# A change to a kernel

A Trainium2 kernel in Tile. Each change is traced through the code before it is run; then its result is given, and at the end why.

## The inputs

From the reference program:

~~~python
kernel_name = 'mk_sandwich_d1_jaxref_r4_d6f964'
~~~

The reference program's inputs, by name, type and shape:

~~~text
L0_attn_x: float32 [4, 1024, 256]
L0_attn_ln1_g: float32 [256]
L0_attn_ln1_b: float32 [256]
L0_attn_wq: float32 [256, 256]
L0_attn_wk: float32 [256, 256]
L0_attn_wv: float32 [256, 256]
L0_attn_wo: float32 [256, 256]
L0_attn_bo: float32 [256]
L0_attn_ln2_g: float32 [256]
L0_attn_ln2_b: float32 [256]
L0_attn_w_ff1: float32 [256, 1024]
L0_attn_b_ff1: float32 [1024]
L0_attn_w_ff2: float32 [1024, 256]
L0_attn_b_ff2: float32 [256]
L0_attn_w_d: float32 [256, 256]
L0_attn_b_d: float32 [256]
L0_ffn_norm_w: float32 [256]
L0_ffn_w1: float32 [1024, 256]
L0_ffn_w3: float32 [1024, 256]
L0_ffn_w2: float32 [256, 1024]
L0_ffn_gate_w: float32 [8, 256]
L0_ffn_a1: float32 [8, 16, 256]
L0_ffn_b1: float32 [8, 1024, 16]
L0_ffn_a3: float32 [8, 16, 256]
L0_ffn_b3: float32 [8, 1024, 16]
L0_ffn_a2: float32 [8, 16, 1024]
L0_ffn_b2: float32 [8, 256, 16]
~~~

## The kernel

This version passes the check below. Parts that the changes do not touch are left out, as marked.

~~~python
from contextlib import ExitStack
import concourse.bass as bass
import concourse.tile as tile
from concourse import mybir
from concourse.masks import make_identity, make_upper_triangular
from concourse._compat import with_exitstack
F32 = mybir.dt.float32
U32 = mybir.dt.uint32
I32 = mybir.dt.int32
AF = mybir.ActivationFunctionType
ALU = mybir.AluOpType
AX = mybir.AxisListType
P = 128
D = 256
DC = D // P
HEADS, DH = 4, 64
FF = 1024
FC = FF // P
E, R = 8, 16
SCALING = 2.0
DX = D + E
QK_SCALE = DH ** -0.25
NB, NTOK = 4, 1024
TB = 4
HT = TB // 2
BLK = TB * P
BPB = NTOK // BLK
NBLK = NB * BPB
GROUPS = ((0, 1), (5, 7), (2, 4), (3, 6))
CHIP = [e for g in GROUPS for e in g]
STRIP = E * R // len(GROUPS)
HALF = P // 2
CLASSES = ((0, 2), (0, 3), (1, 2), (1, 3), (0, 1), (2, 3))
SHARE = 80
WARM = 16
CODE = (0.0, 1.0, 3.0, 7.0)
KINDS = [CODE[a] + CODE[b] for a, b in (*CLASSES, (0, 0), (2, 2), (1, 1), (3, 3))]
NK = len(KINDS)
NQ = len(CLASSES) + 2
HB = BLK // 2
FIRST = [BLK * (1 + c) for c in range(len(CLASSES))] + [0, HB]
BEHIND = [r + BLK for r in FIRST[:-2]] + [HB, BLK]
REST = BLK * (1 + len(CLASSES))
ROWS = REST + NBLK * BLK + P
RW = 263
R_LO, R_HI, R_W, R_ID, R_SC, R_SH, R_LM = range(D, D + 7)
ORDER = (("H", 0, 5, None), *(("F", FIRST[c], 7, g) for c, g in enumerate(CLASSES)),
         ("G", REST, 7, None))
V_LN1G, V_LN1B, V_LN2G, V_LN2B, V_BFF2, V_NORM, V_BFF1 = 0, 2, 4, 6, 8, 10, 12
@with_exitstack
def sandwich_kernel(
    ctx: ExitStack,
    tc: tile.TileContext,
    x: bass.AP,
    vecs: bass.AP,
    wqv: bass.AP,
    wk: bass.AP,
    wo: bass.AP,
    bo: bass.AP,
    wff1: bass.AP,
    wff2: bass.AP,
    wd: bass.AP,
    bd: bass.AP,
    a13: bass.AP,
    gate: bass.AP,
    w1: bass.AP,
    w3: bass.AP,
    b1: bass.AP,
    b3: bass.AP,
    a2: bass.AP,
    w2: bass.AP,
    b2: bass.AP,
    out: bass.AP,
):
    nc = tc.nc
    PSUM = bass.MemoryType.PSUM
    wp = ctx.enter_context(tc.tile_pool(name="wp", bufs=1))
    sm = ctx.enter_context(tc.tile_pool(name="sm", bufs=2))
    xp = ctx.enter_context(tc.tile_pool(name="xp", bufs=2))
    zp = ctx.enter_context(tc.tile_pool(name="zp", bufs=2))
    sp = ctx.enter_context(tc.tile_pool(name="sp", bufs=2))
    bp = ctx.enter_context(tc.tile_pool(name="bp", bufs=1))
    x1p = ctx.enter_context(tc.tile_pool(name="x1p", bufs=2))
    gp = ctx.enter_context(tc.tile_pool(name="gp", bufs=4))
    qp = ctx.enter_context(tc.tile_pool(name="qp", bufs=2))
    mp1 = ctx.enter_context(tc.tile_pool(name="mp1", bufs=1))
    mp2 = ctx.enter_context(tc.tile_pool(name="mp2", bufs=2))
    ps = ctx.enter_context(tc.tile_pool(name="ps", bufs=2, space=PSUM))
    phh = ctx.enter_context(tc.tile_pool(name="phh", bufs=1, space=PSUM))
    pyy = ctx.enter_context(tc.tile_pool(name="pyy", bufs=1, space=PSUM))
    dr = ctx.enter_context(tc.tile_pool(name="dr", bufs=1, space=bass.MemoryType.DRAM))
    rows = dr.tile([ROWS, RW], F32, tag="rows", name="rows")
    kept = dr.tile([NBLK * BLK, RW], F32, tag="kept", name="kept")
    lines = dr.tile([NBLK + 1, 3, BLK], F32, tag="lines", name="lines")
    ident = wp.tile([P, P], F32, tag="ident", name="ident")
    make_identity(nc, ident)
    ones = wp.tile([P, P], F32, tag="ones", name="ones")
    nc.gpsimd.memset(ones, 1.0)
    neghalf = wp.tile([P, 2 * TB], F32, tag="neghalf", name="neghalf")
    nc.gpsimd.memset(neghalf, -0.5)
    eidx = mp2.tile([P, E, R], F32, tag="m0", name="eidx")
    for e in range(E):
        nc.gpsimd.memset(eidx[:, e, :], float(e))
    eidx_f = eidx.rearrange("p e r -> p (e r)")
    before = wp.tile([P, P], F32, tag="before", name="before")
    make_upper_triangular(nc, before, 1.0, diag=False)
    floors = wp.tile([P, TB, 2, 3], F32, tag="floors", name="floors")
    steps = wp.tile([P, TB, 2, 3], F32, tag="steps", name="steps")
    for g in range(3):
        nc.gpsimd.memset(floors[:, :, :, g], float(2 * g + 2))
        nc.gpsimd.memset(steps[:, :, :, g], CODE[g + 1] - CODE[g])
    kinds = wp.tile([P, TB, NK], F32, tag="kinds", name="kinds")
    for c in range(NK):
        nc.gpsimd.memset(kinds[:, :, c], KINDS[c])
    behind = wp.tile([P, TB, NQ], F32, tag="behind", name="behind")
    starts = wp.tile([P, TB, 2], F32, tag="starts", name="starts")
    for c in range(NQ):
        nc.gpsimd.memset(behind[:, :, c], float(BEHIND[c]))
    for c in range(2):
        nc.gpsimd.memset(starts[:, :, c], float(FIRST[4 + c]))
    count = sm.tile([P, TB + 1, NK], F32, tag="count", name="count")
    for c in range(NK):
        nc.gpsimd.memset(count[:, 0, c : c + 1], float(
            FIRST[c] if c < 4 else FIRST[c] - SHARE if c < 6
            else FIRST[c] - FIRST[c - 2] + SHARE if c < 8 else 0))
    short = wp.tile([P, NQ], F32, tag="short", name="short")
    nc.gpsimd.memset(short, 0.0)
    flank = wp.tile([P, 2], F32, tag="flank", name="flank")
    for k in range(4):
        for c in range(2):
            nc.gpsimd.memset(flank[k * STRIP : (k + 1) * STRIP, c : c + 1],
                             ((-1.0, 1.0), (1.0, 0.0))[k % 2][c])
    cbds = []
    for c in range(DC):
        t = wp.tile([P, P], F32, tag=f"cbd{c}", name=f"cbd{c}")
        nc.gpsimd.memset(t, 0.0)
        cbds.append(t)
    xts, zs = {}, {}
    def tokens(ap, i):
        return ap[i * BLK : (i + 1) * BLK, :].rearrange("(p t) d -> p t d", t=TB)
    def load_z(i):
        if i in (2, 3):
            zs[i] = sp.tile([P, TB, RW], F32, tag="row", name=f"z_{i}")[:, :, 0:D]
        else:
            zs[i] = zp.tile([P, TB, D], F32, tag="z", name=f"z_{i}")
        if i > 1:
            nc.sync.dma_start(out=zs[i], in_=tokens(x, i))
            return
        for t, eng in ((0, nc.sync), (HT, nc.scalar)):
            eng.dma_start(out=zs[i][:, t : t + HT, :], in_=tokens(x, i)[:, t : t + HT, :])
    def load_w(eng, src, shape, name, pattern=None, **kw):
        t = wp.tile(shape, F32, tag=name, name=name)
        eng.dma_start(out=t, in_=src.rearrange(pattern, **kw) if pattern else src)
        return t
    def load_ranks(src, name):
        t = wp.tile([P, src.shape[-1]], F32, tag=name, name=name)
        for e in range(E):
            to = CHIP.index(e) * R
            nc.sync.dma_start(out=t[to : to + R, :], in_=src[e * R : (e + 1) * R, :])
        return t
    load_z(0)
    vec = load_w(nc.sync, vecs, [P, 20], "vec")
    wqv_c = wqv.rearrange("(c p) f -> p c f", p=P)
    wq_raw = mp2.tile([P, DC, D], F32, tag="m1", name="wq_raw")
    nc.sync.dma_start(out=wq_raw, in_=wqv_c[:, :, 0:D])
    gate_s = load_w(nc.scalar, gate, [P, DC, E], "gate_s", "(c p) f -> p c f", p=P)
    wk_s = load_w(nc.scalar, wk, [P, DC, D], "wk_s", "(c p) f -> p c f", p=P)
    load_z(1)
    wv_s = wp.tile([P, DC, D], F32, tag="wv_s", name="wv_s")
    nc.scalar.dma_start(out=wv_s, in_=wqv_c[:, :, D : 2 * D])
    wo_s = load_w(nc.scalar, wo, [P, DC, D], "wo_s", "(c p) f -> p c f", p=P)
    bo_s = load_w(nc.scalar, bo.partition_broadcast(P), [P, D], "bo_s")
    wff2_s = mp1.tile([P, FC, D], F32, tag="actA", name="wff2_s")
    nc.sync.dma_start(out=wff2_s, in_=wff2.rearrange("(c p) f -> p c f", p=P))
    wd_s = wp.tile([P, DC, DX], F32, tag="wd_s", name="wd_s")
    nc.sync.dma_start(out=wd_s[:, :, 0:D], in_=wd.rearrange("(c p) f -> p c f", p=P))
    bd_s = wp.tile([P, DX], F32, tag="bd_s", name="bd_s")
    nc.sync.dma_start(out=bd_s[:, 0:D], in_=bd.partition_broadcast(P))
    load_z(2)
    wff1_s = load_w(nc.sync, wff1, [P, DC, FF], "wff1_s", "(c p) f -> p c f", p=P)
    load_z(3)
    w1_s = load_w(nc.sync, w1, [P, DC, FF], "w1_s", "(c p) f -> p c f", p=P)
    b1_s = load_ranks(b1, "b1_s")
    w3_s = load_w(nc.sync, w3, [P, DC, FF], "w3_s", "(c p) f -> p c f", p=P)
    b3_s = load_ranks(b3, "b3_s")
    w2_s = load_w(nc.sync, w2, [P, FC, D], "w2_s", "(c p) f -> p c f", p=P)
    b2_s = load_ranks(b2, "b2_s")
    held = []
    free = {"V": 0.0, "A": 0.0, "G": 0.0}
    pe, idle = [0.0], [0.0]
    homes = [(ps, "ps"), (ps, "ps"), (pyy, "py0"), (pyy, "py1"),
             *((phh, f"ph{k}{a}") for k in range(2) for a in range(2))]
    slots, last = [0.0] * len(homes), [0]
    def now():
        return pe[0] / 2400.0 + idle[0]
    def plan(engine, cost, after):
        free[engine] = max(free[engine], now(), after) + cost
        return free[engine] + 0.35
    def V(cost, after=0.0, locks=0):
        at = max(free["V"], now(), after)
        held[:] = [h for h in held if h[1] > now()]
        for begin, end in held:
            if locks and begin < at < end:
                after = at = end
                locks -= 1
        return plan("V", cost, after)
    table = ["exp"]
    def A(cost, after=0.0, of=None):
        if of and of != table[0]:
            table[0] = of
            cost += 1.3
        return plan("A", cost, after)
    def G(cost, after=0.0, holds=True):
        end = plan("G", cost, after)
        if holds:
            held.append((free["G"] - cost, free["G"]))
        return end
    later, at_end = [], {}
    def defer(key, after, cost, do):
        later.append((key, after, cost, do))
    def catch_up(key=None, soon=None, by=None):
        while later:
            if soon is not None and max(free["G"], later[0][1]) > soon:
                break
            if by is not None and max(free["G"], now(), later[0][1]) + later[0][2] > by + 0.3:
                break
            if key is not None and key not in [k for k, *_ in later]:
                break
            what, after, cost, do = later.pop(0)
            do()
            at_end[what] = G(cost, after)
    def calm():
        return free["V"] - 0.5
    def psum(name):
        last[0] = slots.index(min(slots))
        slots[last[0]] = 1e9
        pool, tag = homes[last[0]]
        return pool.tile([P, BLK], F32, tag=tag, name=name)
    def read_out(end, slot=None):
        slots[last[0] if slot is None else slot] = end
        return end
    def blk(shape, tag, name):
        return bp.tile(shape, F32, tag=tag, name=name)
    def small(shape, tag, name, bufs=None):
        return sm.tile(shape, F32, tag=tag, name=name, **({"bufs": bufs} if bufs else {}))
    def mm(out_, lhsT, rhs, start, stop, **kw):
        k, m = lhsT.shape[0], lhsT.shape[-1]
        part = "rows" if k < P else "columns" if m in (HALF, STRIP) else "all"
        pe[0] += 4 * max(rhs.shape[-1], 150) * (k if k < P else m if part != "all" else P) // P
        turn(part)
        nc.tensor.matmul(out_, lhsT=lhsT, rhs=rhs, start=start, stop=stop, **kw)
    array = ["all"]
    def turn(part):
        if part != array[0]:
            pe[0] += 900 if (array[0], part) == ("rows", "all") else 420
            array[0] = part
    def flip(out_, in_):
        turn("all")
        pe[0] += 2 * P
        nc.tensor.transpose(out_, in_, ident)
    def vcol(v, c):
        return vec[:, v + c : v + c + 1]
    def tiles(name, n=TB):
        return (small([P, n, 6], "st", f"st_{name}", 8),
                small([P, n, 2], f"mv{name[:2]}", f"mv_{name}", 6))
    def stats(t, st, mv, js, after=0.0, o=0):
        for j in js:
            nc.vector.bn_stats(out=st[:, j - o, :], in_=t[:, j, 0:D])
            nc.vector.bn_aggr(out=mv[:, j - o, :], in_=st[:, j - o, :])
            end = V(0.57, after)
        return end
    def rsqrt(mv, eps, name, after=0.0):
        n = mv.shape[1]
        a = small([P, n], "rsa", f"rsa_{name}", 8)
        r = small([P, n], "rs", f"rs_{name}", 8)
        nc.vector.tensor_scalar(a, mv[:, :, 1], eps, None, ALU.add)
        e = V(0.2, after, 1)
        catch_up(by=e)
        nc.gpsimd.tensor_tensor(r, a, neghalf[:, 0:n], ALU.pow)
        return a, r, G(1.1 if n == TB else 0.8, e)
    def rsqrt2(mv, eps, eps2, r, name, after=0.0):
        n = mv.shape[1]
        a = small([P, n], "r2a", f"r2a_{name}", 6)
        nc.vector.tensor_scalar(a, mv[:, :, 1], 1 + eps2, eps * eps2, ALU.mult, ALU.add)
        e = V(0.2, after, 1)
        catch_up(by=e)
        nc.gpsimd.tensor_tensor(r, a, neghalf[:, 0:n], ALU.pow)
        return G(1.1 if n == TB else 0.8, e)
    def less_mean(mv, r, name):
        m = small([P, mv.shape[1]], "lm", f"lm_{name}", 8)
        nc.vector.scalar_tensor_tensor(m, mv[:, :, 0], -1.0, r, ALU.mult, ALU.mult)
        return m, V(0.3, 0.0, 1)
    def normalize(dst, src, mv, r, lm, lm_end, who, o=0):
        ends = []
        for k, w in enumerate(who):
            j = o + k
            if w == "V":
                nc.vector.tensor_scalar(
                    dst[:, j, :], src[:, j, 0:D], mv[:, k, 0:1], r[:, k : k + 1],
                    ALU.subtract, ALU.mult,
                )
                ends.append(V(0.55, 0.0, 1))
            else:
                nc.scalar.activation(
                    dst[:, j, :], src[:, j, 0:D], AF.Identity, bias=lm[:, k : k + 1],
                    scale=r[:, k : k + 1],
                )
                ends.append(A(0.6, lm_end))
        return max(ends)
    def transposed(src, name, evacuate):
        for c in range(DC):
            pt = psum(f"pt_{name}_{c}")
            for j in range(TB):
                flip(pt[:, j * P : (j + 1) * P], src[:, j, c * P : (c + 1) * P])
            evacuate(c, pt)
            end = read_out(A(0.7, now() + 0.2))
            yield end if c == DC - 1 else 0.0
    wq_s = wp.tile([P, DC, DX], F32, tag="wq_s", name="wq_s")
    bq_s = wp.tile([P, DX], F32, tag="bq_s", name="bq_s")
    nc.gpsimd.memset(bq_s[:, D:DX], 0.0)
    wff2d_s = wp.tile([P, FC, DX], F32, tag="wff2d", name="wff2d")
    bff1_s = wp.tile([P, FC], F32, tag="bff1", name="bff1")
    def centred(dst, w, cols, name, cost):
        n = dst[0].shape[-1]
        pw = psum(name)
        for c in range(DC):
            mm(pw[:, 0:n], ones, w[:, c, cols], c == 0, c == DC - 1)
        for c in range(DC):
            nc.vector.scalar_tensor_tensor(
                dst[c], pw[:, 0:n], -1.0 / D, w[:, c, cols], ALU.mult, ALU.add
            )
            e = V(cost, now() + 0.2)
        return read_out(e)
    ARRIVE = {"z0": 3.3, "z1": 9.1, "wqv": 8.6, "wff2": 14.6, "z2": 15.0, "wff1": 18.0, "z3": 19.0, "x": 48.0}
    def prepare_q():
        yield ARRIVE["wqv"]
        for c in range(DC):
            nc.vector.tensor_scalar(gate_s[:, c, :], gate_s[:, c, :], vcol(V_NORM, c), None, ALU.mult)
            V(0.1)
        nc.scalar.activation(wq_s[:, 0, 0:D], wq_raw[:, 0, :], AF.Copy, scale=vcol(V_LN1G, 0))
        A(0.45)
        nc.vector.tensor_scalar(wq_s[:, 1, 0:D], wq_raw[:, 1, :], vcol(V_LN1G, 1), None, ALU.mult)
        V(0.41)
        centred([gate_s[:, c, :] for c in range(DC)], gate_s, slice(0, E), "pcg", 0.1)
        for g, (a, b) in enumerate(GROUPS):
            nc.vector.tensor_copy(
                wq_s[:, :, D + 2 * g : D + 2 * g + 2], gate_s[:, :, a : b + 1 : b - a]
            )
            V(0.1)
        yield lambda: 0 in heads
        pb = psum("pbq")
        for c in range(DC):
            mm(pb[:, 0:D], vcol(V_LN1B, c).to_broadcast([P, P]), wq_raw[:, c, :], c == 0, c == DC - 1)
        nc.vector.tensor_copy(bq_s[:, 0:D], pb[:, 0:D])
        read_out(V(0.4, now() + 0.2))
        nc.scalar.activation(wk_s[:, 0, :], wk_s[:, 0, :], AF.Copy, scale=vcol(V_LN1G, 0))
        A(0.45)
        nc.scalar.activation(wk_s[:, 1, :], wk_s[:, 1, :], AF.Copy, scale=vcol(V_LN1G, 1))
        A(0.45)
        yield 0.0
    def prepare_attn():
        yield ARRIVE["wqv"] + 1.0
        yield lambda: 0 in heads
        bv = small([P, DC], "bv", "bv", 1)
        pv = psum("pv")
        for v in range(DC):
            for c in range(DC):
                mm(pv[:, v : v + 1], wv_s[:, c, v * P : (v + 1) * P], vcol(V_LN1B, c),
                   c == 0, c == DC - 1)
        nc.vector.tensor_copy(bv, pv[:, 0:DC])
        yield read_out(V(0.15, now() + 0.2))
        pw = psum("pw")
        for v in range(DC):
            mm(pw[:, 0:D], bv[:, v : v + 1].to_broadcast([P, P]), wo_s[:, v, :], v == 0, v == DC - 1)
        nc.vector.tensor_tensor(bo_s, bo_s, pw[:, 0:D], ALU.add)
        nc.vector.tensor_scalar(bo_s, bo_s, 1.0 / HEADS, None, ALU.mult)
        read_out(V(0.8, now() + 0.2))
        for c in range(DC):
            nc.vector.tensor_scalar(wv_s[:, c, :], wv_s[:, c, :], vcol(V_LN1G, c), None, ALU.mult)
            V(0.41)
        yield 0.0
    a13_s = wp.tile([P, DC, 2 * P], F32, tag="a13_s", name="a13_s")
    a2_s = wp.tile([P, FC, P], F32, tag="a2_s", name="a2_s")
    eid = wp.tile([P, 1], F32, tag="eid", name="eid")
    eids = wp.tile([P, len(CLASSES)], F32, tag="eids", name="eids")
    def prepare_ranks():
        yield lambda: once.done and 1 in flipped
        pe_ = psum("peid")
        flip(pe_[:, 0:P], eidx_f)
        nc.vector.tensor_copy(eid, pe_[:, 0:1])
        read_out(V(0.15, now() + 0.2))
        for k, g in enumerate(CLASSES):
            for j in range(4):
                nc.gpsimd.memset(eids[j * STRIP : (j + 1) * STRIP, k : k + 1],
                                 2.0 * (g[j % 2] - j))
            G(0.3)
        nc.gpsimd.tensor_scalar(eids, eids, eid[:, 0:1], None, ALU.add)
        G(0.3)
        raw = mp1.tile([P, DC, 2 * P], F32, tag="actB", name="a13_raw")
        raw2 = mp1.tile([P, FC, P], F32, tag="actA", name="a2_raw")
        nc.sync.dma_start(out=raw, in_=a13.rearrange("(c p) f -> p c f", p=P))
        nc.sync.dma_start(out=raw2, in_=a2.rearrange("(c p) f -> p c f", p=P))
        yield now() + 8.0
        for t, r_, n in ((a13_s.rearrange("p c (a k) -> p (c a) k", a=2),
                          raw.rearrange("p c (a k) -> p (c a) k", a=2), 2 * DC), (a2_s, raw2, FC)):
            for g, (a, b) in enumerate(GROUPS):
                nc.scalar.copy(
                    t[:, :, g * STRIP : (g + 1) * STRIP].rearrange("p n (i r) -> p n i r", r=R),
                    r_.rearrange("p n (e r) -> p n e r", r=R)[:, :, a : b + 1 : b - a, :],
                )
                A(0.25 + n * STRIP / 1000.0)
            yield 0.0
    folded, sums_of = [], []
    def weight_sums():
        f = max(len(sums_of) - 1, 0)
        if not sums_of:
            pw = psum("pbf")
            sums_of.append((pw, last[0]))
        pw = sums_of[0][0]
        for c in range(DC):
            mm(pw[:, 2 * f : 2 * f + 2], wff1_s[:, c, f * P : (f + 1) * P],
               vec[:, V_LN2G + c : V_LN2B + c + 1 : V_LN2B - V_LN2G], c == 0, c == DC - 1)
        sums_of.append(f)
    def prepare_ff():
        yield ARRIVE["wff2"]
        wff2T = mp1.tile([P, DC, FF], F32, tag="actB", name="wff2T")
        for c in range(DC):
            for h in range(2):
                pt = psum(f"pwt_{c}_{h}")
                for j in range(4):
                    flip(pt[:, j * P : (j + 1) * P], wff2_s[:, h * 4 + j, c * P : (c + 1) * P])
                nc.scalar.copy(wff2T[:, c, h * BLK : (h + 1) * BLK], pt)
                e = read_out(A(0.6, now() + 0.2))
                yield 0.0
        wdT = mp2.tile([P, DC, D], F32, tag="m1", name="wdT")
        bdT = mp2.tile([P, D], F32, tag="wt", name="bdT")
        pt = psum("pwdt")
        for e_ in range(DC):
            for c in range(DC):
                flip(pt[:, e_ * D + c * P : e_ * D + (c + 1) * P], wd_s[:, c, e_ * P : (e_ + 1) * P])
        nc.scalar.copy(wdT.rearrange("p e d -> p (e d)"), pt)
        read_out(A(0.6, now() + 0.2))
        pt = psum("pbdt")
        for c in range(DC):
            flip(pt[:, c * P : (c + 1) * P], bd_s[:, c * P : (c + 1) * P])
        nc.scalar.copy(bdT, pt[:, 0:D])
        e = read_out(A(0.45, now() + 0.2))
        yield e
        pw = psum("pwdg")
        for e_ in range(DC):
            g = wq_s[:, e_, D:DX]
            for c in range(DC):
                mm(pw[:, c * E : (c + 1) * E], wdT[:, e_, c * P : (c + 1) * P], g,
                   e_ == 0 and c == 0, False, skip_group_check=True)
            mm(pw[:, DC * E : (DC + 1) * E], bdT[:, e_ * P : (e_ + 1) * P], g, False, e_ == DC - 1,
               skip_group_check=True)
        nc.vector.tensor_copy(
            wd_s[:, :, D:DX], pw[:, 0 : DC * E].rearrange("p (c e) -> p c e", e=E)
        )
        nc.vector.tensor_copy(bd_s[:, D:DX], pw[:, DC * E : (DC + 1) * E])
        yield read_out(V(0.25, now() + 0.2))
        for f in range(FC):
            pw = psum(f"pwd_{f}")
            for c in range(DC):
                mm(pw[:, 0:DX], wff2T[:, c, f * P : (f + 1) * P], wd_s[:, c, :], c == 0, c == DC - 1)
            nc.vector.tensor_copy(wff2d_s[:, f, :], pw[:, 0:DX])
            read_out(V(0.4, now() + 0.2))
            yield 0.0
        folded.append(True)
        pw = psum("pbd")
        for c in range(DC):
            mm(pw[:, 0:DX], vcol(V_BFF2, c).to_broadcast([P, P]), wd_s[:, c, :], c == 0, c == DC - 1)
        nc.vector.tensor_tensor(bd_s, bd_s, pw[:, 0:DX], ALU.add)
        read_out(V(0.4, now() + 0.2))
        yield 0.0
        yield lambda: len(sums_of) > FC
        pw, slot = sums_of[0]
        sums = pw[:, 0 : 2 * FC].rearrange("p (f k) -> p f k", k=2)
        less = small([P, FC], "lessff", "lessff", 1)
        nc.vector.tensor_scalar(less, sums[:, :, 0], -1.0 / D, None, ALU.mult)
        nc.vector.tensor_tensor(bff1_s, vec[:, V_BFF1 : V_BFF1 + FC], sums[:, :, 1], ALU.add)
        yield read_out(V(0.3, now() + 0.2), slot)
        for h in range(2):
            cols = slice(h * BLK, (h + 1) * BLK)
            pc = psum(f"pc1_{h}")
            for j in range(4):
                k = 4 * h + j
                flip(pc[:, j * P : (j + 1) * P], less[:, k : k + 1].to_broadcast([P, P]))
            for c in range(DC):
                nc.vector.scalar_tensor_tensor(
                    wff1_s[:, c, cols], wff1_s[:, c, cols], vcol(V_LN2G, c), pc, ALU.mult, ALU.add
                )
                e = V(0.69, now() + 0.2)
            read_out(e)
            yield 0.0
    rrs, qTs, norms, mixes, kmaxes, ksums, kzs, xgs = {}, {}, {}, {}, {}, {}, {}, {}
    keyed, summed, attended, stored = set(), set(), set(), {}
    zeds, heads = {}, set()
    def prelude(i):
        if i not in zs:
            load_z(i)
        z = zs[i]
        yield now() + 2.5 if i > 3 else ARRIVE[f"z{i}"]
        st, mv = tiles(f"in{i}")
        for js in ((0, 1), (2, 3)):
            yield lambda: i < 2 or free["V"] < now() + 0.5
            stats(z, st, mv, js)
        rr = rrs[i] = small([P, TB], "rr", f"rr_x{i}", 3)
        if 0 < i < 4:
            lm = small([P, TB], "lm", f"lm_z{i}", 8)
            nc.vector.tensor_scalar(lm, mv[:, :, 0], -1.0, None, ALU.mult)
            V(0.15)
            rsqrt2(mv, 1e-5, 1e-5, rr, f"x{i}")
            nc.gpsimd.tensor_tensor(lm, lm, rr, ALU.mult)
            e = G(0.5)
            norms[i] = mv
            yield lambda: 0 in heads if i == 1 else now() > e and free["A"] < now() + 1.5
            zeds[i] = normalize(z, z, mv, rr, lm, e, "AAAA")
        else:
            yield rsqrt2(mv, 1e-5, 1e-5, rr, f"x{i}")
            norms[i] = mv
            yield lambda: i < 4 or i - 2 in summed
            lm, e = less_mean(mv, rr, f"z{i}")
            zeds[i] = normalize(z, z, mv, rr, lm, e, "VAVA")
    def front(i):
        b, h = divmod(i, BPB)
        def new(what, shape):
            pool, tag = {
                1: {"hT": (bp, "h2T"), "q": (mp1, "copy"), "k0": (gp, "g"), "k1": (gp, "g")},
                0: {},
            }.get(i if i < 2 else 3 if i == 2 else i % 2 * 3, {
                "hT": (mp2, "u0"), "q": (mp2, "tT"), "k0": (mp2, "act0"), "k1": (mp2, "act1"),
            }).get(what, (bp, what))
            return pool.tile(shape, F32, tag=tag, name=f"{what}_{i}")
        yield lambda: i in zeds
        z = zs[i]
        yield zeds[i]
        hT = new("hT", [P, DC, BLK])
        def to_h(c, pt):
            nc.scalar.copy(hT[:, c, :], pt)
        for he in transposed(z, f"h{i}", to_h):
            yield 0.0
        heads.add(i)
        yield he
        yield lambda: zeroth.done
        q = new("q", [P, TB, DX])
        qsum = small([P, TB, HEADS], "qsum", f"qsum_{i}")
        q16 = q[:, :, 0:D].rearrange("p t (h d) -> p t h d", h=HEADS)
        for jj in range(0, TB, 2):
            for j in (jj, jj + 1):
                pq = psum(f"pq_{i}_{j}")
                for c in range(DC):
                    mm(pq[:, 0:DX], hT[:, c, j * P : (j + 1) * P], wq_s[:, c, :], c == 0, c == DC - 1)
                nc.vector.tensor_tensor(q[:, j, :], pq[:, 0:DX], bq_s, ALU.add)
                read_out(V(0.42, now() + 0.2))
                if i in (2, 3):
                    weight_sums()
                if j == jj:
                    yield 0.0
            qmax = small([P, 2, HEADS], "qmax", f"qmax_{i}_{jj}", 3)
            qs = q16[:, jj : jj + 2]
            nc.vector.tensor_reduce(qmax, qs, AX.X, ALU.max)
            nc.vector.tensor_tensor(
                qs, qs, qmax.unsqueeze(3).to_broadcast([P, 2, HEADS, DH]), ALU.subtract
            )
            qe = V(1.35)
            nc.scalar.activation(q[:, jj : jj + 2, 0:D], q[:, jj : jj + 2, 0:D], AF.Exp, scale=QK_SCALE)
            qe = A(0.6, qe, "exp")
            yield 0.0
        wide = small([P, TB], "wide", f"wide_{i}")
        nc.vector.reciprocal(wide, rrs[i])
        yield lambda: i < 6 or 2 * i - 11 in turned
        xgs[i] = small([P, TB, E], "xg", f"xg_{i}", 6)
        nc.vector.tensor_tensor(
            xgs[i], q[:, :, D:DX], wide.unsqueeze(2).to_broadcast([P, TB, E]), ALU.mult
        )
        V(0.3, 0.0, 1)
        if h == 0:
            kmaxes[b] = small([P, DC, BPB], "kmax", f"kmax_{b}", 3)
        kmax = kmaxes[b]
        ks = []
        for c in range(DC):
            k = new(f"k{c}", [P, BLK])
            ks.append(k)
            pk = psum(f"pk_{i}_{c}")
            for cc in range(DC):
                mm(pk, wk_s[:, cc, c * P : (c + 1) * P], hT[:, cc, :], cc == 0, cc == DC - 1)
            nc.vector.tensor_reduce(kmax[:, c, h : h + 1], pk, AX.X, ALU.max)
            nc.scalar.copy(k, pk)
            read_out(max(V(0.7, now() + 0.2), A(0.6, now() + 0.2)))
            if c == DC - 1:
                keyed.add(i)
            yield 0.0
        yield lambda: h == 0 or b in ksums
        kbias = small([P, DC], "kbias", f"kbias_{i}", 4)
        if h == 0:
            nc.vector.tensor_scalar(kbias, kmax[:, :, 0], -QK_SCALE, None, ALU.mult)
        else:
            nc.vector.tensor_reduce(kbias, kmax, AX.X, ALU.max)
            nc.vector.tensor_scalar(kbias, kbias, -QK_SCALE, None, ALU.mult)
        kb = V(0.3)
        ksum = small([P, DC], "ksum", f"ksum_{i}", 4)
        for c in range(DC):
            nc.scalar.activation(
                ks[c], ks[c], AF.Exp, bias=kbias[:, c : c + 1], scale=QK_SCALE,
                accum_out=ksum[:, c : c + 1],
            )
            ke = A(0.7, kb, "exp")
        if h == 0:
            ksums[b] = (kbias, ksum)
        else:
            kbias0, ksum0 = ksums[b]
            less = small([P, DC], "less", f"less_{b}")
            nc.vector.tensor_tensor(less, kbias, kbias0, ALU.subtract)
            nc.scalar.activation(less, less, AF.Exp)
            e = A(0.2, V(0.15), "exp")
            yield max(e, ke)
            nc.vector.tensor_tensor(ksum0, ksum0, less, ALU.mult)
            nc.vector.tensor_tensor(ksum, ksum, ksum0, ALU.add)
            nc.vector.reciprocal(ksum, ksum)
            V(0.4, max(e, ke))
        yield max(qe, calm())
        nc.vector.tensor_reduce(qsum, q16, AX.X, ALU.add)
        nc.vector.reciprocal(qsum, qsum)
        nc.vector.tensor_tensor(
            q16, q16, qsum.unsqueeze(3).to_broadcast([P, TB, HEADS, DH]), ALU.mult
        )
        yield V(2.6, 0.0, 1)
        yield lambda: i < 2 or i - 2 in attended
        qT = qp.tile([P, DC, BLK], F32, tag="qT", name=f"qT_{i}")
        qTs[i] = qT
        def to_q(c, pt):
            nc.scalar.copy(qT[:, c, :], pt)
        for _ in transposed(q, f"q{i}", to_q):
            yield 0.0
        yield lambda: i != 3 or 2 in summed
        kt = new("q", [P, TB, D])
        for jj in range(0, TB, 2):
            pt = psum(f"pkt_{i}_{jj}")
            for j in (jj, jj + 1):
                for c in range(DC):
                    flip(pt[:, (j - jj) * D + c * P : (j - jj) * D + (c + 1) * P],
                         ks[c][:, j * P : (j + 1) * P])
            nc.scalar.copy(kt[:, jj : jj + 2, :].rearrange("p t d -> p (t d)"), pt)
            end = read_out(A(0.6, now() + 0.2))
            yield 0.0
        yield end
        yield lambda: i == 0 or i - 1 in summed
        pz = psum(f"pz_{i}")
        for c in range(DC):
            for n in range(TB):
                mm(pz[:, c * D : (c + 1) * D], kt[:, n, c * P : (c + 1) * P], z[:, n, :],
                   n == 0, n == TB - 1)
        if h == 0:
            kz = mp1.tile([P, DC, D], F32, tag="kz", name=f"kz_{b}")
            kzs[b] = kz
            nc.vector.tensor_copy(kz.rearrange("p c d -> p (c d)"), pz)
            read_out(V(0.6, now() + 0.2))
            summed.add(i)
            return
        kz = kzs[b]
        for c in range(DC):
            nc.vector.scalar_tensor_tensor(
                kz[:, c, :], kz[:, c, :], less[:, c : c + 1], pz[:, c * D : (c + 1) * D],
                ALU.mult, ALU.add,
            )
        yield read_out(V(0.9, now() + 0.2))
        yield lambda: b == 0 or i - 2 in attended
        zk = mix = mp1.tile([P, DC, D], F32, tag="mix", name=f"mix_{b}")
        pt = psum(f"pzk_{b}")
        for cc in range(DC):
            for c in range(DC):
# ... lines 673 to 700 left out
    def prefill(k):
        if k == 0:
            none.append(mp2.tile([P, BLK], F32, tag="m0", name="none"))
            nc.gpsimd.memset(none[0], float(NBLK * BLK))
            G(0.6)
        m = NBLK * BLK // 4
        nc.sync.dma_start(
            out=rows[k * m : (k + 1) * m, :].rearrange("(p n) d -> p n d", p=P),
            in_=none[0][:, 0:RW].unsqueeze(1).to_broadcast([P, m // P, RW]),
        )
    SPARE = (2, 3, 6)
    AFTER = {4: 0, 5: 1, 6: 2, 7: 4}
    fed, turned, flipped, tails = set(), set(), set(), []
    def middle(i):
        pool, tag = (sp, "row") if i in SPARE else (xp, "x")
        xt = xts[i] = pool.tile([P, TB, RW], F32, tag=tag, name=f"x_{i}")
# ... lines 717 to 719 left out
        _, r, e = rsqrt(norms[i], 1e-5, f"x{i}")
        pool, tag = (mp1, "actB") if i == 1 else (x1p, "x1")
        x1 = pool.tile([P, TB, D], F32, tag=tag, name=f"x1_{i}", bufs=1)
        yield e
# ... lines 724 to 747 left out
        _, r, re = rsqrt(mv, 1e-5, f"x1_{i}", e)
        aside = {1: "u0", 3: "act", 5: "act"}.get(i)
        yield lambda: aside != "u0" or 2 in keyed and 3 in summed
        yield lambda: i < 2 or (i - 2 if i < 7 else i - 1) in fed
        yield lambda: aside != "act" or ranked.done
        if aside == "act":
            both = mp1.tile([P, 2 * DC, BLK], F32, tag="actA", name=f"x1T_{i}")
            x1T, h2T = both[:, 0:DC, :], both[:, DC : 2 * DC, :]
        else:
            (pool, tag), (pool2, tag2) = (
                ((mp2, "u0"), (mp2, "tT")) if i == 1 else ((mp1, "copy"), (bp, "h2T"))
            )
            x1T = pool.tile([P, DC, BLK], F32, tag=tag, name=f"x1T_{i}")
            h2T = pool2.tile([P, DC, BLK], F32, tag=tag2, name=f"h2T_{i}")
        def to_x1(c, pt):
            nc.scalar.copy(x1T[:, c, :], pt)
# ... lines 764 to 775 left out
        W = BLK // 2
        for hf in range(2):
            ts = slice(hf * W, (hf + 1) * W)
            gs = []
            if aside == "act":
                four = mp1.tile([P, FC // 2, BLK], F32, tag="actB", name=f"g_{i}_{hf}")
            for fp in range(FC // 2):
# ... lines 783 to 785 left out
                else:
                    pool, tag = (mp2, ("yacc", "wt")[fp % 2]) if i == 1 else (gp, "g")
                    g = pool.tile([P, BLK], F32, tag=tag, name=f"g_{i}_{hf}_{fp}")
                gs.append(g)
# ... lines 790 to 807 left out
            y = x1p.tile([P, HT, DX], F32, tag="y", name=f"y_{i}_{hf}")
# ... lines 809 to 829 left out
    def in_halves(rank, starts):
        both = small([P, rank.shape[1], 2], f"both{rank.shape[1]}", "both", 1)
        nc.vector.tensor_tensor(both, rank[:, :, 4:6], starts, ALU.min)
        nc.vector.tensor_tensor(rank[:, :, 6:8], rank[:, :, 6:8], rank[:, :, 8:10], ALU.add)
        nc.vector.tensor_tensor(rank[:, :, 6:8], rank[:, :, 6:8], both, ALU.add)
        V(0.3, 0.0, 3)
    gates = [0]
    def behind_gates():
        seen, late = gates[0], now() + 9.0
        yield lambda: gates[0] > seen or now() > late
    def tail(i, hf, y, mv, e):
# ... lines 841 to 875 left out
        at = sm.tile([P, TB, 8], U32, tag="at", name=f"at_{i}")
# ... lines 877 to 897 left out
        def weights():
            atf = small([P, TB, 2], "atf", f"atf_{i}")
            nc.vector.tensor_copy(atf, at[:, :, 0:2])
            e0, e1 = atf[:, :, 0], atf[:, :, 1]
            nc.vector.tensor_tensor(xt[:, :, R_LO], e0, e1, ALU.min)
            nc.vector.tensor_tensor(xt[:, :, R_HI], e0, e1, ALU.max)
            sg = small([P, TB], "sg", f"sg_{i}")
            nc.vector.tensor_tensor(sg, e1, e0, ALU.is_gt)
            nc.vector.scalar_tensor_tensor(sg, sg, 0.5, th, ALU.subtract, ALU.mult)
            nc.vector.tensor_scalar(xt[:, :, R_W], sg, 0.5, None, ALU.add)
            return V(1.2, d, 5)
        last = i == NBLK - 1
        yield e
        if last:
# ... lines 912 to 942 left out
        of = rank[:, :, 0:NQ]
# ... lines 944 to 952 left out
        to = sm.tile([P, TB], I32, tag="to", name=f"to_{i}")
# ... lines 954 to 959 left out
        catch_up(by=e)
# ... lines 961 to 964 left out
        routed[i] = G(4.4, e, False) + 3.0
        if i in (ORDER[0][2], NBLK - 1):
            if last:
                yield from behind_gates()
            cs = slice(NQ - 2 if i < NBLK - 1 else 0, NQ)
            have = small([P, 1, NK], "have", f"have_{i}", 1)
            nc.vector.tensor_copy(have, counts[i + 1][:, 0:1, :])
# ... lines 972 to 976 left out
    def normed(dst, row, end, js=range(TB)):
        ends = []
        for j in js:
            sc, sh = row[:, j, R_SC : R_SC + 1], row[:, j, R_SH : R_SH + 1]
            if j % 2 == 0:
                nc.vector.tensor_scalar(dst[:, j, :], row[:, j, 0:D], sc, sh, ALU.mult, ALU.add)
                ends.append(V(0.41, end, 1))
            else:
                nc.scalar.activation(dst[:, j, :], row[:, j, 0:D], AF.Identity, bias=sh, scale=sc)
                ends.append(A(0.6, end))
        return max(ends)
    def scatter(dst, at, src, last_row, group):
        ins = nc.gpsimd.indirect_dma_start(
            out=dst[:, :], out_offset=bass.IndirectOffsetOnAxis(ap=at, axis=0), in_=src,
            in_offset=None, bounds_check=last_row, oob_is_err=False,
        ).ins
        if group in groups:
            tc.declare_no_dep(ins, group=group, reason="no two of these rows are the same")
        groups.add(group)
        tc.add_to_no_dep_group(group, ins)
# ... lines 997 to 999 left out
    def banks(k, name):
        return [phh.tile([P, BLK], F32, tag=f"ph{k}{a}", name=f"{name}_{a}") for a in range(2)]
    def prepare(n, kind, src, pair_of=None):
        row = sp.tile([P, TB, RW], F32, tag="row", name=f"row_{n}")
        line = lines[NBLK if n == "all" else n]
        at = 0
        for w, ap in src:
# ... lines 1007 to 1012 left out
        u0 = mp2.tile([P, 2, BLK], F32, tag="u0", name=f"u0_{n}")
        t = u0.rearrange("p a n -> p (a n)").rearrange("p (t d) -> p t d", d=D)
        whose = small([P, 3, TB], "whose", f"whose_{n}")
        nc.vector.tensor_copy(whose, row[:, :, R_LO : R_W + 1].rearrange("p t c -> p c t"))
        we = V(0.2, 0.0, 1)
        te = normed(t, row, 0.0)
        to = sm.tile([P, TB], I32, tag="back", name=f"back_{n}")
        nc.vector.tensor_scalar(to, row[:, :, R_ID], 0.0, float(NBLK * BLK), ALU.max, ALU.min)
        V(0.15)
        yield we
        pm = psum(f"pm_{n}")
        flip(pm[0 : 3 * TB, 0:P], whose.rearrange("p c t -> p (c t)"))
        m0 = mp2.tile([P, BLK], F32, tag="m0", name=f"m0_{n}")
        m1 = mp2.tile([P, BLK], F32, tag="m1", name=f"m1_{n}")
        wt = mp2.tile([P, BLK], F32, tag="wt", name=f"wt_{n}")
# ... lines 1028 to 1031 left out
        def spread(dst, what, cols=slice(0, BLK)):
            nc.sync.dma_start(out=dst, in_=line[what, cols].partition_broadcast(dst.shape[0]))
        if kind == "F":
# ... lines 1035 to 1037 left out
            bw = zp.tile([P, FF], F32, tag="z", name=f"bw_{n}")
            two = gp.tile([P, BLK], F32, tag="g", name=f"aw_{n}")
# ... lines 1040 to 1061 left out
        tT = mp2.tile([P, DC, BLK], F32, tag="tT", name=f"tT_{n}")
        def to_t(c, pt):
            nc.scalar.activation(tT[:, c, :], pt, AF.Copy, scale=vcol(V_NORM, c))
# ... lines 1065 to 1074 left out
        else:
            dm = mp2.tile([P, BLK], F32, tag="yacc", name=f"dm_{n}")
# ... lines 1077 to 1083 left out
        yield at_end[key] - 1.5
        us = [u0]
        if kind == "F":
            pu = psum(f"pu_{n}")
            for c in range(DC):
                mm(pu, aw[:, c, :], tT[:, c, :], c == 0, c == DC - 1)
            nc.vector.tensor_tensor(u0[:, 0, :], pu, m0, ALU.mult)
            e = read_out(V(0.69, now() + 0.2))
            us += [bw, b2w]
        elif kind == "H":
            pu = psum(f"pu_{n}")
            for a in range(2):
# ... lines 1096 to 1102 left out
            for k, m in enumerate((m0, dm)):
                nc.vector.tensor_tensor(
                    u0[:, k, :].rearrange("p (a n) -> p a n", a=2),
                    pu.rearrange("p (a n) -> p a n", a=2),
                    m[:, 0:HB].unsqueeze(1).to_broadcast([P, 2, HB]), ALU.mult,
# ... lines 1108 to 1110 left out
        else:
            us.append(mp1.tile([P, 2, BLK], F32, tag="copy", name=f"u1_{n}"))
# ... lines 1113 to 1122 left out
    def experts(n, kind):
        row, to, tT, m0, m1, wt, us, ready = moe[n]
        low, high = slice(0, HALF), slice(HALF, P)
        strips = [slice(k * STRIP, (k + 1) * STRIP) for k in range(4)]
        def new(tag, name):
            return mp2.tile([P, BLK], F32, tag=tag, name=f"{name}_{n}")
        def base(f, ph, b, cs=range(DC)):
            fs = slice(f * P, (f + 1) * P)
            for a in range(2) if kind == "H" else (b,):
                for c in cs:
                    if kind == "H":
                        mm(ph[b][:, a * HB : (a + 1) * HB], W13[a][0][:, c, fs],
                           tT[:, c, b * HB : (b + 1) * HB], a == 0 and c == 0, False,
                           skip_group_check=True)
                    else:
                        mm(ph[b], W13[a][0][:, c, fs], tT[:, c, :], c == 0,
                           kind == "F" and c == DC - 1)
        def silu(to, h, after, cost=0.6):
            if len(fed) < NBLK:
                nc.scalar.activation(to, h, AF.Tanh, scale=0.5)
                e = A(cost, after)
                nc.vector.scalar_tensor_tensor(to, to, 1.0, h, ALU.add, ALU.mult)
                return V(cost + 0.09, e)
            nc.scalar.activation(to, h, AF.Silu)
            return A(cost, after, "silu")
        def gated(to, h3, halved, after, cost=0.69):
            gates[0] += 1
            if halved:
                nc.vector.scalar_tensor_tensor(to, to, 0.5, h3, ALU.mult, ALU.mult)
            else:
                nc.vector.tensor_tensor(to, to, h3, ALU.mult)
            return V(cost, after)
        def swiglu(h1, h3, th, after, cost=0.69):
            e = silu(th, h1, after, cost - 0.09)
            return gated(th, h3, len(fed) < NBLK, e, cost)
        def inner(f, k, ph):
            fs = slice(f * P, (f + 1) * P)
# ... lines 1160 to 1174 left out
        def down(f, acts):
            if kind == "G":
                for k in range(2):
                    mm(py[k], a2_s[:, f, :], acts[k], f == 0, f == FC - 1)
                return
            for k in range(2):
                for h, r in enumerate((low, high)):
                    mm(py[0][r, k * HB : (k + 1) * HB], a2_s[:, f, r],
                       acts[k][:, h * HB : (h + 1) * HB], f == 0 and k == 0,
                       f == FC - 1 and k == 1, skip_group_check=True)
        def mixed(f, acts, e):
            ac = halves[f // 4][:, f % 4, :]
            for k, (x0, x1, op) in enumerate((
                (acts[1], acts[0], ALU.subtract), (ac, wt, ALU.mult), (ac, acts[0], ALU.add)
            )):
                if final and f == FC - 1:
                    nc.vector.tensor_tensor(ac, x0, x1, op)
                    at_end[n, f, k] = V(0.69)
                    continue
                defer((n, f, k), e, 1.28,
                      lambda x0=x0, x1=x1, op=op: nc.gpsimd.tensor_tensor(ac, x0, x1, op))
        def halved(f, ph, turned):
# ... lines 1197 to 1207 left out
            for k, act, bank in both:
                e[k] = gated(act, bank[1], len(fed) < NBLK, e[k])
            return acts, e, read
        def down_two(f, four):
            pa = psum(f"pya_{n}_{f}")
            for k in range(4):
                g = ORDER[n][3][k % 2]
                mm(pa[strips[k], :], a2_s[:, f + k // 2, strips[g]], four[k // 2][k % 2], True, True)
            if f == 0:
                nc.vector.tensor_copy(yacc, pa)
            else:
                nc.vector.tensor_tensor(yacc, yacc, pa, ALU.add)
            return read_out(V(0.69, now() + 0.2))
# ... lines 1221 to 1223 left out
        def share(j):
            return po[j // 2][:, j % 2 * D : (j % 2 + 1) * D]
        def up(j, f):
            mm(share(j), halves[f // 4][:, f % 4, j * P : (j + 1) * P], w2_s[:, f, :],
               j % 2 == 0 and f == 0, False, skip_group_check=True)
# ... lines 1229 to 1243 left out
        def end(jj, m):
# ... lines 1245 to 1284 left out
            def store(j):
                if m == TB:
                    nc.gpsimd.tensor_tensor(o[:, j, :], o[:, j, :], row[:, j, 0:D], ALU.add)
                scatter(out, to[:, j : j + 1], o[:, j, :], NBLK * BLK - 1, "out")
                if j == TB - 1:
                    ended.add(n)
# ... lines 1291 to 1319 left out
        def taken():
            nonlocal py
            py = [pyy.tile([P, BLK], F32, tag=f"py{a}", name=f"py_{n}_{a}") for a in range(2)]
        def value_tiles(k):
            t = ("actA", "actB")[k]
            halves[k] = mp1.tile([P, FC // 2, BLK], F32, tag=t, name=f"{t}_{n}")
        def whole_base(f):
            if f:
                pair[0] = 1 - pair[0]
            ph = banks(pair[0], f"ph_{n}_{f}")
            for a in range(2):
                base(f, ph, a)
            return ph
# ... lines 1333 to 1383 left out
        py, fixed = None, False
        if kind == "F":
# ... lines 1386 to 1391 left out
            yacc = mp2.tile([P, BLK], F32, tag="yacc", name=f"yacc_{n}")
            e, e1, free_at = 0.0, 0.0, [0.0, 0.0]
            pend, begun = [], None
            for f in range(FC):
# ... lines 1396 to 1413 left out
                if f and f % 2 == 0:
                    yield max(made, e - 1.4)
                    down_two(f - 2, pend)
                    pend = []
                elif alone and f < FC - 1:
                    yield max(free_at[1 - mine], e - 1.2)
                    begun = banks(1 - mine, f"ph_{n}_{f + 1}")
# ... lines 1421 to 1457 left out
    class Stream:
        def __init__(self, may, *gs):
            self.steps = (h for g in gs for h in g())
            self.may = may
            self.ready, self.done, self.long = 0.0, False, False
        def can(self, banks=True):
            if self.done or not self.may() or banks and min(slots) > now() + 0.2:
                return False
            self.may = always
            return self.ready <= now()
        def step(self):
            h = next(self.steps, None)
            self.long = isinstance(h, tuple)
            if self.long:
                h = h[0]
            if h is None:
                self.done = True
            elif callable(h):
                self.may = h
            else:
                self.ready = h
    def always():
        return True
    EN = mybir.EngineType
    with tc.manual_schedule(engines={EN.PE, EN.DVE, EN.Activation, EN.Pool}):
# ... lines 1483 to 1486 left out
        preludes = [
            Stream(lambda i=i: i < 4 or i - 2 in summed, lambda i=i: prelude(i))
            for i in range(NBLK)
        ]
        fronts = [Stream(always, lambda i=i: front(i)) for i in range(NBLK)]
        zeroth = Stream(always, prepare_q)
        first = Stream(always, prepare_attn)
        once = Stream(always, prepare_ff)
        ranked = Stream(always, prepare_ranks)
        blocks = [
            Stream(lambda i=i: i < 2 or (stored.get(AFTER[i]) == 2 if i in AFTER else i - 2 in attended and i in summed),
                   lambda i=i: middle(i))
            for i in range(NBLK)
        ]
        ready = [
# ... lines 1502 to 1507 left out
        def blocks_rows(kind, at):
            w = HB if kind == "H" else BLK
            return [(w, rows[a : a + w, :]) for a in (at, at + HB)[: BLK // w]]
        def sides():
            yield from closing
            yield from preludes
            yield zeroth
            yield from ready
            yield from tails
            yield from fronts
            yield from blocks
            yield first
            yield once
            yield ranked
        def side():
            catch_up(soon=now() + 0.2)
            can = [s for s in sides() if s.can()]
            return min(can, key=lambda s: s.long, default=None)
        def filler():
            return next((s for s in finals if s.can(False)), None)
        def wait(main=None):
            at = [s.ready for s in [*sides(), *finals, *([main] if main else [])]
                  if not s.done]
            at += [min(slots) - 0.2, *routed.values()]
            at += [max(free["G"], later[0][1])] if later else []
            idle[0] += max(min((t for t in at if t > now()), default=now()) - now(), 0.05)
        for n, (kind, *_) in enumerate(ORDER):
# ... lines 1535 to 1542 left out
            while not main.done:
                s = side()
                if s:
                    s.step()
                elif main.can(False):
                    main.step()
                elif filler():
                    filler().step()
                else:
                    wait(main)
        while not all(f.done for f in finals):
# ... lines 1554 to 1562 left out
    flag = sm.tile([P, 1], F32, tag="flag", name="flag")
    nc.vector.tensor_reduce(flag, short, AX.X, ALU.max)
    flag_i = sm.tile([P, 1], I32, tag="flag_i", name="flag_i")
    nc.vector.tensor_copy(flag_i, flag)
    lacking = nc.values_load(flag_i[0:1, 0:1], min_val=0, max_val=1)
    with tc.If(lacking > 0):
        with tc.For_i(0, NBLK, 1) as i:
            groups.clear()
            closing.clear()
# ... lines 1572 to 1582 left out
_VECS = ["attn_ln1_g", "attn_ln1_b", "attn_ln2_g", "attn_ln2_b", "attn_b_ff2", "ffn_norm_w", "attn_b_ff1"]
def kernel(**inputs):
# ... lines 1585 to 1614 left out
    for name, a in laid.items():
        a = _np.ascontiguousarray(a)
        arrays[f"in_{name}_dram"] = a
        args.append(nc.dram_tensor(f"in_{name}_dram", a.shape, _mybir.dt.from_np(a.dtype), kind="ExternalInput").ap())
    args.append(nc.dram_tensor("out_0_dram", (NB * NTOK, D), F32, kind="ExternalOutput").ap())
# ... lines 1620 to 1624 left out
~~~

## The check

Each version is built for the chip and then run in the instruction-level simulator with its race detector on. The run must end, and the outputs must be finite and agree with the reference within bounds. A version can fail by a data race, a semaphore race, a deadlock, NaN or inf, wrong values, a read of memory that it has not written, or a refusal by the build. The simulator fills memory that was never written with NaN and refuses most reads of bytes that still belong to an earlier tile. Tile gives a tile its slot at its first write; tiles of one tag take their slots in the order in which the code first writes them, while other ready work may be reordered; a deadlock over slots is found when the kernel is built.

## Change 1, to the kernel above

~~~diff
--- before.py
+++ after.py
@@ -141,6 +141,8 @@
     def load_z(i):
         if i in (2, 3):
             zs[i] = sp.tile([P, TB, RW], F32, tag="row", name=f"z_{i}")[:, :, 0:D]
+        elif i == NBLK - 1:
+            zs[i] = mp1.tile([P, TB, D], F32, tag="actB", name=f"z_{i}")
         else:
             zs[i] = zp.tile([P, TB, D], F32, tag="z", name=f"z_{i}")
         if i > 1:
@@ -499,6 +501,8 @@
     def prelude(i):
         if i not in zs:
             load_z(i)
+        if i == NBLK - 2:
+            load_z(i + 1)
         z = zs[i]
         yield now() + 2.5 if i > 3 else ARRIVE[f"z{i}"]
         st, mv = tiles(f"in{i}")
~~~

### Trace

1. Hunk 1, `load_z`: block 7 (`NBLK - 1`, NBLK = 4·2 = 8) leaves `zp` tag "z" (bufs=2) for `mp1` tag "actB" (bufs=1), shape [P, 4, 256] F32. Hunk 2, `prelude(6)`: `load_z(7)` is called at its first step, before prelude 7 exists as a running stream. PSUM, shapes of readers and DRAM indices are unchanged.

2. Name and source. `zs[7]` is written whole by one DMA, since i > 1 takes `nc.sync.dma_start(out=zs[i], in_=tokens(x, i))`. `prelude(7)` then finds `i not in zs` false and does not load twice. Rows 7·512 to 4095 of x are in bounds. Closed.

3. Space and legality. z_7 needs 4·256·4 = 4096 bytes per partition. The tag already holds `wff2T` [P, 2, 1024], 8192 bytes, so the slot does not grow. SBUF operands stay SBUF operands. The "z" tag loses one user, so bw tiles follow z_6 in that rotation; fewer waits there. Closed.

4. Other users of "actB", one slot: `wff2T` (prepare_ff), `x1_1` (`(mp1, "actB") if i == 1`), `a13_raw` (prepare_ranks), `four` as `g_3_0`, `g_3_1`, `g_5_0`, `g_5_1` (`aside == "act"` for i = 3, 5), then `value_tiles(1)` in the experts. Each later tile waits until the former has no remaining accessor. PE, DVE, Activation and Pool are under `manual_schedule`, so their instructions stay in the order written.

5. Life of z_7. First write: the first step of prelude 6, which `Stream(lambda i=i: i < 4 or i - 2 in summed ...)` opens at 4 in summed. Last printed read in the front: `mm(pz..., z[:, n, :])` in `front(7)`. Question: can any other actB tile be first written between those points? If so, its writer waits on a PE matmul issued later, possibly behind users of that tile.

6. What must precede pz_7. `front(7)` passes `i < 6 or 2 * i - 11 in turned`, so 3 in turned; then `i - 2 in attended`, so 5 in attended; then 6 in summed. Block 5 starts only when `stored.get(AFTER[5]) == 2`, with AFTER[5] = 1. Where `turned` and `attended` are filled is left out; their names and the conditions place them inside the middle or tail of those blocks.

7. When 4 enters summed. `front(4)` needs 2 in attended for qT and 3 in summed for pz; for h == 0 it then adds itself at once, with no wait on 3 attended, on any fed value or on `ranked`.

8. When g_3_0 is written. `middle(3)` may start at 1 attended and 3 summed, but its feed-forward needs `(i - 2) in fed`, so 1 in fed, and `ranked.done`. `prepare_ranks` itself needs `once.done and 1 in flipped`, issues `a13_raw` into actB, and yields `now() + 8.0`. That is a long chain, while front 4 only needs attention of block 2. Preludes also stand ahead of fronts and blocks in `sides()`. So the load of z_7 most likely comes before g_3_0, perhaps before a13_raw.

9. Following that order: slot history is ..., z_7, g_3_0. The writer of g_3_0 (a compute engine in fixed order) waits for pz_7. If turned(3) is set after block 3's feed-forward, as a tail over its output would do, pz_7 is written in the PE queue behind block 3's second matmuls, which read g_3_0. PE waits for g_3_0, g_3_0 waits for PE: a cycle. With a13_raw behind z_7, the scalar copies into `a13_s` stall ahead of normalize of z_7 on Activation, the same cycle.

10. Question: does a late load escape? Suppose z_7 is written after g_3_1. Then `g_5_0` must come after pz_7. Block 5 must already be attended before `front(7)` makes qT; nothing in the printed conditions makes middle 5 wait for 7 in summed: its lambdas ask `3 in fed` and `ranked.done`. Front 7 still needs eight transposes for qT, kt in two steps and pz, against the norm and transposes of middle 5. This is a race of the model clock, unguarded; losing it gives the same cycle with g_5_0.

11. Data race or stale read: Tile orders the slot handover, so an early load waits for the old tile's release rather than overwriting. A sync-queue DMA held so also holds later sync DMAs. No wrong bytes follow.

12. Weighing: naming, bounds and space close. The single actB slot stays occupied by z_7 across a span in which g_3_x and perhaps a13_raw or g_5_0 are needed, with fixed engine orders. The left-out lines leave the exact moment of `turned` open, but no printed gate protects the order. The forecast is a deadlock over slots found at build.

Verdict before the run: it deadlocks (chance of passing: 20 in 100).

### Result

The version deadlocked.

~~~text
DeadlockException: Deadlock detected!
Tile x_6_2676 (needed by I-2677, InstDMACopy from kernel.py::721) is waiting for a slot of tag 'row' of pool 'sp' (bufs=2); all of that tag's slots are held by x_2_1024, x_3_1127.
Tile x_5_2365 (needed by I-2366, InstDMACopy from kernel.py::721) is waiting for a slot of tag 'x' of pool 'xp' (bufs=2); all of that tag's slots are held by x_1_277, x_4_1797.
Tile bw_2_4644 (needed by I-4646, InstDMACopy from kernel.py::1048) is waiting for a slot of tag 'z' of pool 'zp' (bufs=2); all of that tag's slots are held by bw_1_4261, z_6_1498.
Tile g_3_0_2226 (needed by I-2232, InstActivation from kernel.py::801) is waiting for a slot of tag 'actB' of pool 'mp1' (bufs=1); all of that tag's slots are held by z_7_1500.
Tile pf_2_1_3_2367 (needed by I-2369, InstMatmult from kernel.py::253) is waiting for a slot of tag 'ps' of pool 'ps' (bufs=2); all of that tag's slots are held by pf_3_0_0_2227, pt_q6_0_2340.
If the tiles on a line above must be live at the same time, raise bufs= for their tag or give some of them another tag.
  line 1624, in kernel: with _tile.TileContext(nc) as tc:
~~~

## Why change 1 failed

Another version passed the same check. Against the failing version:

~~~diff
--- before.py
+++ after.py
@@ -142,7 +142,7 @@
         if i in (2, 3):
             zs[i] = sp.tile([P, TB, RW], F32, tag="row", name=f"z_{i}")[:, :, 0:D]
         elif i == NBLK - 1:
-            zs[i] = mp1.tile([P, TB, D], F32, tag="actB", name=f"z_{i}")
+            zs[i] = mp2.tile([P, TB, D], F32, tag="u0", name=f"z_{i}")
         else:
             zs[i] = zp.tile([P, TB, D], F32, tag="z", name=f"z_{i}")
         if i > 1:
~~~

The message's core is `g_3_0_2226`, waiting for the only slot of tag `actB` (pool `mp1`, bufs=1), held by `z_7_1500`. The change gave z_7 that tag and loads it in `prelude(6)`, right after z_6, before g_3_0 is first written. The last printed read of z_7 is the `pz` matmul of `front(7)`, issued only after `yield lambda: i == 0 or i - 1 in summed`, so after 6 is summed.

g_3_0's writer is the activation `I-2232`, likely the reader of `pf_3_0_0_2227`, so that tile keeps a `ps` slot. The other is held by `pt_q6_0_2340`, whose `nc.scalar.copy` stands behind that activation. Under `manual_schedule` Activation keeps its written order. The matmul `I-2369` into `pf_2_1_3_2367` therefore gets no `ps` slot and stops PE. The sums of block 6 follow pt_q6_0, and pz_7 follows them, so likely pz_7 stands behind `I-2369`: the cycle closes. The `x`, `row` and `z` lines are likely consequences.

The deciding rule: a tile takes its slot at its first write, as the check states, and keeps it until its last accessor is done, which is why the message lists `z_7_1500` as the holder. The passing kernel put z_7 in `zp`, never in front of g_3_0. The repair's `mp2` tag `u0` (bufs=2) frees actB and keeps the early load; it cures the cycle.

On a chip. The build stops while the instructions are being ordered, so no program exists and nothing reaches a chip.

The trace in hindsight. The forecast was right. Step 8 decided it, with steps 5 and 6: z_7 is loaded before g_3_0 and read last after 6 is summed. Step 9 closed the loop by a guess on left-out lines, "If turned(3) is set after block 3's feed-forward"; the message instead shows PE stopped at `I-2369` for a `ps` slot, held by pf_3_0_0 and pt_q6_0. The doubts "perhaps before a13_raw" (step 8) and "a13_raw behind z_7" (step 9) are settled: `ranked.done` puts a13_raw ahead of g_3_0, and a13_raw is not among the waiting tiles, so it preceded z_7. Step 10's late load did not occur.

To carry over. When a tile is moved to a bufs=1 tag and its load is pulled forward in a manually ordered kernel, list that tag's other tiles and check that the moved tile's last read is issued before the next one's first write, counting the PSUM slots that a stalled reader keeps.
